# A change to a kernel

A Trainium2 kernel in raw Bass for eight cores. Each change is traced through the code before it is run; then its result is given, and at the end why.

## The inputs

The reference program's inputs, by name, type and shape, before any split over the cores:

~~~text
L0_attn_x: float32 [8, 2048, 1024]
L0_attn_Wq: float32 [1024, 1024]
L0_attn_Wk: float32 [1024, 1024]
L0_attn_Wv: float32 [1024, 1024]
L0_attn_Wo: float32 [1024, 1024]
L0_attn_gamma: float32 [1024]
L0_attn_beta: float32 [1024]
L0_attn_Wg1: float32 [1024, 64]
L0_attn_Wg2: float32 [64, 1024]
L0_ffn_W: float32 [1024, 1024]
L0_ffn_b: float32 [1024]
L0_ffn_lora_down: float32 [4, 100]
L0_ffn_lora_up: float32 [50, 4]
L0_ffn_down_aux: float32 [100, 1024]
L0_ffn_up_aux: float32 [1024, 50]
~~~

## The kernel

This version passes the check below. Parts that the changes do not touch are left out, as marked.

~~~python
import numpy as np
import ml_dtypes
import concourse.bass as bass
import concourse.mybir as mybir
from concourse.bass_utils import run_bass_kernel_spmd
F32 = mybir.dt.float32
BF16 = mybir.dt.bfloat16
I32 = mybir.dt.int32
AF = mybir.ActivationFunctionType
ALU = mybir.AluOpType
T = 2048
E = 1024
H = 16
DH = 64
CH = 128
NCH = T // CH
NPAIR = H // 2
NTILE = T // 128
TB = 256
NB = T // TB
EPS = 1e-5
NRING = 6
WQ, WK, WV, WF, WO = range(5)
BF = np.dtype(ml_dtypes.bfloat16)
def A(ten, row0, col0, dims, rowcount=None):
    stride = ten.shape[1]
    if rowcount is None:
        rowcount = ten.shape[0] - row0
    return bass.AP(ten, row0 * stride + col0, [[stride, rowcount]] + list(dims))
def _build_slopes(n):
    def po2(m):
        start = 2.0 ** (-(2.0 ** (-(np.log2(m) - 3))))
        return [start * start ** i for i in range(m)]
    if np.log2(n).is_integer():
        return po2(n)
    closest = 2 ** int(np.floor(np.log2(n)))
    return po2(closest) + _build_slopes(2 * closest)[0::2][: n - closest]
# ... lines 38 to 56 left out
    lamcols = np.zeros((128, H + NPAIR))
# ... lines 58 to 63 left out
        lamcols=lamcols.astype(BF).astype(np.float32), identb=np.eye(128, dtype=BF))
# ... lines 65 to 67 left out
    at = {i: [] for i in range(-1, n)}
# ... lines 69 to 116 left out
def four(kind, b):
    return [(kind, b, u) for u in range(4)]
def both(w):
    s = []
    for k in range(4):
        s += [("st", w, k, 1), ("st", w, k + 4, 0)]
    return s + [("st", w, k, 1) for k in range(4, 8)]
def make_steps():
# ... lines 125 to 130 left out
    s += [("st", WK, k, 0) for k in range(4)] + both(WK) + [("half",)]
    s += [("ld", WV, 0), ("ld", WV, 1), ("ld", WV, 2), ("ld", WV, 3), ("ld", WV, 4), ("xst", 4), ("xst", 5), ("xn", 4), ("xn", 5)]
    s += [("ld", WV, k) for k in range(5, 8)]
    s += [("lp",), ("lu", 0), ("lu", 1), ("st", WF, 0, 0), ("t1", 0), ("st", WF, 1, 0), ("t1", 1),
# ... lines 135 to 151 left out
    s += block_steps(1, four("V", 2) + four("O", 0) + four("F", 2))
    for b in range(2, NB - 3):
        s += block_steps(b, four("Q", b + 1) + four("O", b - 1) + four("F", b + 1) + four("K", b + 1)
                         + four("V", b + 1))
    for b in range(NB - 3, NB - 1):
        s += block_steps(b, four("Q", b + 1) + four("O", b - 1) + four("K", b + 1) + four("V", b + 1))
    b = NB - 1
    g, h = 2 * b, 2 * b + 1
    s += [("s", g, 0), ("F", b - 1, 0), ("s", g, 1), ("qkv", g), ("kt", g), ("F", b - 1, 1),
          ("sv", g), ("ost", g), ("gd", b, 0), ("s", h, 0), ("F", b - 1, 2), ("F", b - 1, 3),
          ("s", h, 1), ("gd", b, 1), ("kvm", g), ("O", b - 1, 0), ("no", g), ("O", b - 1, 1),
          ("qkv", h), ("sv", h), ("ost", h), ("O", b - 1, 2), ("nt", g), ("O", b - 1, 3), ("F", b, 0),
          ("y", g), ("no", h), ("F", b, 1), ("F", b, 2), ("nt", h), ("F", b, 3), ("y", h),
          ("OL", 0, 0), ("OL", 0, 1)] + [("OM", v) for v in range(4)]
    return s
def build():
    nc = bass.Bass("TRN2", target_bir_lowering=False)
    dx = nc.dram_tensor("x", [T, E], F32, kind="ExternalInput").ap()
    dxt = nc.dram_tensor("xt", [NB * 128, 2048], F32, kind="ExternalInput").ap()
    dws = [nc.dram_tensor(n, [E, E], F32, kind="ExternalInput").ap()
           for n in ("wq", "wk", "wv", "wt", "wo")]
    dwg1 = nc.dram_tensor("wg1", [128, 512], F32, kind="ExternalInput").ap()
    dwg2 = nc.dram_tensor("wg2", [128, 512], F32, kind="ExternalInput").ap()
    dcol = nc.dram_tensor("cols", [128, 48], F32, kind="ExternalInput").ap()
    ddaux = nc.dram_tensor("daux", [100, E + 64], F32, kind="ExternalInput").ap()
    duaux = nc.dram_tensor("uauxt", [50, E + 128], F32, kind="ExternalInput").ap()
    dmaskt = nc.dram_tensor("maskt", [128, H * CH], BF16, kind="ExternalInput").ap()
    dlamqb = nc.dram_tensor("lamqb", [128, 1024], BF16, kind="ExternalInput").ap()
    didb = nc.dram_tensor("identb", [128, 128], BF16, kind="ExternalInput").ap()
    dy = nc.dram_tensor("y", [NB * 128, 2048], F32, kind="ExternalOutput").ap()
    cur = 16768
    off = {}
    def mk(name, shape, dt, at=None):
        nonlocal cur
        size = shape[1] * (2 if dt == BF16 else 4)
        if at is None:
            cur = (cur + 63) // 64 * 64
            at = cur
            cur += size
        off[name] = at
        return nc.alloc_sbuf_tensor_at(name, shape, dt, offset=at)
    WS = [mk(n, [128, 8192], BF16) for n in ("WQ", "WK", "WV", "WF", "WO")]
    WG1 = mk("WG1", [128, 1024], BF16)
    WG2 = mk("WG2", [128, 512], BF16)
    RING = [mk(f"RING{i}", [128, 1024], F32) for i in range(NRING)]
    XN = [mk(f"XN{i}", [128, 1024], BF16) for i in range(2)]
    XNT = [mk(f"XNT{i}", [128, 2048], BF16) for i in range(3)]
    QT = [mk(f"QT{i}", [128, 2048], BF16) for i in range(3)]
    KT = [mk(f"KT{i}", [128, 2048], BF16) for i in range(2)]
    VO = [mk(f"VO{i}", [128, 2048], BF16) for i in range(2)]
    G = [mk(f"G{i}", [128, 2048], BF16) for i in range(2)]
    TH = mk("TH", [128, 2048], F32)
    UN = mk("UN", [128, 1024], BF16)
    YT = mk("YT", [128, 2048], BF16)
    SAB = mk("SAB", [128, 2048], BF16)
    QH = [mk(f"QH{i}", [128, 1024], BF16) for i in range(2)]
    KTM = mk("KTM", [128, 1024], BF16)
    KVS = [mk(f"KVS{i}", [128, 512], BF16) for i in range(2)]
    KVD = mk("KVD", [128, 512], BF16)
    ON = mk("ON", [128, 1024], BF16)
    SG = [mk(f"SG{i}", [128, 512], F32) for i in range(2)]
    MASKT = mk("MASKT", [128, 2048], BF16)
    LAMQB = mk("LAMQB", [128, 1024], BF16)
    LAMKB = mk("LAMKB", [128, 1024], BF16)
    LAMCB = mk("LAMCB", [128, 512], BF16)
    IDB = mk("IDB", [128, 128], BF16)
    WARM = mk("WARM", [128, 1], BF16)
    TD = [mk(f"TD{i}", [128, 512], BF16) for i in range(2)]
    U4 = mk("U4", [128, 1024], BF16)
    COLS = mk("COLS", [128, 48], F32)
    HALF = mk("HALF", [128, 16], F32)
    BSX = [mk(f"BSX{i}", [128, 12], F32) for i in range(2)]
    BSO = [mk(f"BSO{i}", [128, 12], F32) for i in range(2)]
    MVX = [mk(f"MVX{i}", [128, 2], F32) for i in range(2)]
    RSX = [mk(f"RSX{i}", [128, 1], F32) for i in range(2)]
    MVO = [mk(f"MVO{i}", [128, 2], F32) for i in range(2)]
    RSO = [mk(f"RSO{i}", [128, 2], F32) for i in range(2)]
    VEX = [mk(f"VEX{i}", [128, 1], F32) for i in range(2)]
    VEO = [mk(f"VEO{i}", [128, 1], F32) for i in range(2)]
    EXPO = mk("EXPO", [128, 1], F32)
    assert cur <= 229344, f"sbuf over budget: {cur}"
    DAUXB = mk("DAUXB", [100, 1088], BF16, at=off["YT"])
    UAUXB = mk("UAUXB", [50, 1152], BF16, at=off["SAB"])
    PR = [nc.alloc_psum_tensor(f"pr{i}", [128, 512], F32) for i in range(4)]
    PS = nc.alloc_psum_tensor("ps", [128, 1024], F32)
    PO = nc.alloc_psum_tensor("po", [128, 1024], F32)
    ABANK = [PS[:, 0:512], PS[:, 512:1024], PO[:, 0:512], PO[:, 512:1024]]
    def sem(name):
        return nc.alloc_semaphore(name)
# ... lines 241 to 243 left out
    s_last = sem("last_stored")
    s_id = sem("ident_loaded")
    s_c = sem("small_loaded")
    s_cols = sem("cols_loaded")
    s_m = sem("mask_loaded")
    s_half = sem("halves_ready")
    s_lam = sem("decays_spread")
    s_bst = sem("bn_stats_done")
    s_expo = sem("exponent_set")
# ... lines 253 to 263 left out
    s_u = sem("unit_summed")
    s_ua = sem("unit_stored_act")
    s_ud = sem("unit_stored_dve")
# ... lines 267 to 279 left out
    s_y = sem("y_ready")
    s_res = sem("residual_added")
    s_fin = sem("last_residual_added")
    STEPS = make_steps()
    LOADS = [("x", t) for t in range(8)]
# ... lines 285 to 288 left out
    RPOS = {e: n for n, e in enumerate(LOADS)}
    def loaded(e):
        return s_ring[RPOS[e] % NRING], 16 * (RPOS[e] // NRING + 1)
    def slot(e):
        return RING[RPOS[e] % NRING]
    TURNS = []
    for st in STEPS:
        if st[0] in ("Q", "K", "V", "F", "O", "OL", "OM", "lp", "lu", "t1", "xt", "kt", "nt", "kvm"):
# ... lines 297 to 299 left out
    TURN = {u: n for n, u in enumerate(TURNS)}
    OTHER = {"xt": s_xte, "kt": s_ktm, "nt": s_un, "kvm": s_kv}
    STREAM = {}
    for st in STEPS:
        if st[0] == "st" and st[2] == 7:
            STREAM[st] = [("st", "QKVF"[st[1]], st[3], u) for u in range(4)]
    SUM, EMPTIED = {}, {}
    na, nd, nu = 0, 0, 0
    for st in STEPS:
        for u in STREAM.get(st, [st + (0,), st + (1,)] if st[0] == "gd" else [st]):
            if u[0] in OTHER:
                EMPTIED[u] = (OTHER[u[0]], u[1] + 1 + (u == ("nt", NCH - 1)))
            elif u in TURN or st in STREAM:
                nu += 1
                SUM[u] = nu
                if u[0] in ("O", "OL", "OM"):
# ... lines 316 to 321 left out
    for st in STEPS:
# ... lines 323 to 329 left out
    def bank(u):
        return PR[TURN[u] % 4]
    def bank16(u):
        return PR[TURN[u] % 4][:].bitcast(BF16)
    def summed(u):
        return s_u, SUM[u]
    def bank_free(u):
        return EMPTIED[BEFORE[u]]
    def stored(kind, b, u):
        return EMPTIED.get((kind, b, u)) or EMPTIED[("st", kind, b, u)]
    WLOADS = [(w, k) for w in (WQ, WK, WF, WV, WO) for k in range(8)]
    def stream_bank(w, b, u):
        return PR[u][:] if b else ABANK[u]
    def sp_program(sp):
        def store(b, h):
            sp.wait_ge(s_res, 4 * b + 2 * h + 2)
            n = RPOS[("r", b, h)]
            sp.dma_start(out=dy[b * 128:(b + 1) * 128, h * 1024:(h + 1) * 1024],
                         in_=RING[n % NRING][:]).then_inc(s_out[n % NRING], 16)
        sp.dma_start(out=IDB[:], in_=didb).then_inc(s_id, 16)
        nout = [0] * NRING
        for n, e in enumerate(LOADS):
# ... lines 352 to 360 left out
            if e[0] == "x":
                if e[1] in (4, 6):
                    sp.wait_ge(s_w[{4: (WF, 2), 6: (WV, 7)}[e[1]]], 16)
                src = dx[e[1] * 128:(e[1] + 1) * 128, :]
            else:
                if e == ("r", 0, 0):
                    sp.wait_ge(s_w[(WO, 3)], 16)
                src = dxt[e[1] * 128:(e[1] + 1) * 128, e[2] * 1024:(e[2] + 1) * 1024]
            if e in (("x", 0), ("x", 1)):
                sp.dma_start(out=RING[i][:, 0:512], in_=src[:, 0:512]).then_inc(s_half_x[e[1]], 16)
                sp.dma_start(out=RING[i][:, 512:1024], in_=src[:, 512:1024]).then_inc(s_ring[i], 16)
            else:
                sp.dma_start(out=RING[i][:], in_=src).then_inc(s_ring[i], 16)
            if e == ("x", 3):
                sp.dma_start(out=COLS[:], in_=dcol).then_inc(s_cols, 16)
            if e == ("x", 5):
                sp.wait_ge(s_w[(WV, 4)], 16)
                for dst, src in ((LAMQB, dlamqb), (MASKT, dmaskt)):
                    sp.dma_start(out=dst[:], in_=src).then_inc(s_m, 16)
        for e in LOADS[-NRING:]:
            if e[0] == "r" and e[1] < NB - 1:
                store(e[1], e[2])
                nout[RPOS[e] % NRING] += 1
        b = NB - 1
        for u in range(2):
            sp.wait_ge(s_res, 4 * b + u + 1)
            sp.dma_start(out=bass.AP(dy.tensor, b * 128 * 2048 + u * 1024, [[2048, 128], [256, 4], [1, 128]]),
                         in_=A(slot(("r", b, u)), 0, 0, [[256, 4], [1, 128]])).then_inc(s_last, 16)
        for v in range(4):
            sp.wait_ge(s_fin, v + 1)
            sp.dma_start(
                out=bass.AP(dy.tensor, b * 128 * 2048 + v * 512 + 128, [[2048, 128], [256, 2], [1, 128]]),
                in_=A(slot(("r", b, v // 2)), 0, v % 2 * 512 + 128, [[256, 2], [1, 128]])).then_inc(s_last, 16)
        for i in range(NRING):
            if nout[i]:
                sp.wait_ge(s_out[i], 16 * nout[i])
        sp.wait_ge(s_last, 6 * 16)
    def dve_program(dve):
        nst = 0
        def mean_var(lo, hi, bst, mv, hi_loaded=None):
            nonlocal nst
            dve.bn_stats(out=bst[:, 0:6], in_=lo)
            if hi_loaded:
                dve.wait_ge(*hi_loaded)
            dve.bn_stats(out=bst[:, 6:12], in_=hi).then_inc(s_bst, 1)
            nst += 1
            dve.wait_ge(s_bst, nst)
            return dve.bn_aggr(out=mv[:], in_=bst[:])
        for st in STEPS:
# ... lines 410 to 438 left out
            elif kind == "half":
                dve.wait_ge(s_cols, 16)
                dve.tensor_scalar(out=HALF[:], in0=COLS[:, 8:24], scalar1=0.5, scalar2=None,
                                  op0=ALU.mult).then_inc(s_half, 1)
            elif kind == "s":
                g, w = st[1], st[2]
# ... lines 445 to 461 left out
            elif kind == "kvm":
# ... lines 463 to 465 left out
                dve.tensor_tensor(out=KVS[(g + 1) % 2][:], in0=KVD[:], in1=bank(st)[:],
                                  op=ALU.add).then_inc(s_kv, 1)
            elif kind == "y":
                g = st[1]
                b, c = g // 2, g % 2
                dve.wait_ge(s_un, g + 1)
                dve.wait_ge(*EMPTIED[("gd", b, 1, 1)])
                if b >= 1 and c == 0:
                    dve.wait_ge(*summed(("O", b - 1, 3)))
# ... lines 475 to 483 left out
            elif kind == "O":
                b, u = st[1], st[2]
                n = 4 * b + u
                dve.wait_ge(*summed(st))
                dve.wait_ge(*stored("F", b, u))
                if n >= 2:
                    dve.wait_ge(s_res, n - 1)
                dve.tensor_tensor(out=SG[n % 2][:], in0=bank(st)[:],
                                  in1=G[b % 2][:, u * 512:(u + 1) * 512],
                                  op=ALU.mult).then_inc(s_ud, 1)
            elif kind == "OL":
                c, u = st[1], st[2]
                n = 4 * (NB - 1) + 2 * c + u
                dve.wait_ge(*summed(st))
                dve.wait_ge(*stored("F", NB - 1, 2 * u + 1))
                dve.wait_ge(s_res, n - 1)
                dve.tensor_tensor(out=SG[n % 2][:], in0=bank(st)[:],
                                  in1=A(G[(NB - 1) % 2], 0, u * 1024 + c * 128, [[256, 4], [1, 128]]),
                                  op=ALU.mult).then_inc(s_ud, 1)
            elif kind == "OM":
                v = st[1]
                e = ("r", NB - 1, v // 2)
                part = SG[v % 2][:, v // 2 * 256:v // 2 * 256 + 256]
                dve.wait_ge(*summed(st))
                dve.wait_ge(*stored("F", NB - 1, v))
                dve.wait_ge(s_res, 4 * (NB - 1) + 1 + v % 2)
                dve.tensor_tensor(out=part, in0=bank(st)[:, 0:256],
                                  in1=A(G[(NB - 1) % 2], 0, v * 512 + 128, [[256, 2], [1, 128]]),
                                  op=ALU.mult).then_inc(s_ud, 1)
                dve.wait_ge(*EMPTIED[st])
                dve.wait_ge(*loaded(e))
                acc = A(slot(e), 0, v % 2 * 512 + 128, [[256, 2], [1, 128]])
                dve.tensor_tensor(out=acc, in0=acc,
                                  in1=A(SG[v % 2], 0, v // 2 * 256, [[128, 2], [1, 128]]),
                                  op=ALU.add).then_inc(s_fin, 1)
    def act_program(act):
        act.wait_ge(s_expo, 1)
        act.activation(out=WARM[:], in_=EXPO[:], func=AF.Silu)
        def ffn_out(b, u, psum, st):
            if b >= 2:
                act.wait_ge(*EMPTIED[("O", b - 2, u)])
            if b == 0 and u == 0:
                act.wait_ge(s_cols, 16)
            for i in range(2):
                oc = 2 * u + i
                ins = act.activation(out=G[b % 2][:, oc * 256:(oc + 1) * 256],
                                     in_=psum[:, i * 256:(i + 1) * 256],
                                     func=AF.Silu, bias=COLS[:, oc:oc + 1])
            ins.then_inc(s_ua, 1)
        for st in STEPS:
# ... lines 534 to 539 left out
            elif kind == "st" and st[2] == 7:
                w, b = st[1], st[3]
                for u in range(4):
# ... lines 543 to 546 left out
                    else:
                        act.activation(out=(QT, KT, VO)[w][b][:, u * 512:(u + 1) * 512],
                                       in_=stream_bank(w, b, u), func=AF.Silu).then_inc(s_ua, 1)
            elif kind == "lam":
                act.wait_ge(s_cols, 16)
                for out, col, n in ((LAMKB, 24, 16), (LAMCB, 40, 8)):
                    act.activation(out=A(out, 0, 0, [[64, n], [1, 64]]),
                                   in_=A(COLS, 0, col, [[1, n], [0, 64]]),
                                   func=AF.Copy).then_inc(s_lam, 1)
            elif kind == "lp":
                act.wait_ge(s_c, 4 * 16)
                act.wait_ge(*summed(st))
                act.activation(out=A(WG1, 0, 64, [[128, 8], [1, 64]]),
                               in_=A(bank(st), 0, 0, [[64, 8], [1, 64]]),
                               func=AF.Copy).then_inc(s_ua, 1)
            elif kind == "lu":
                act.wait_ge(*summed(st))
                act.activation(out=U4[:, st[1] * 512:(st[1] + 1) * 512],
                               in_=bank(st)[:], func=AF.Copy).then_inc(s_ua, 1)
            elif kind == "t1":
                b = st[1]
                act.wait_ge(*summed(st))
                act.activation(out=TD[b % 2][:, 0:256], in_=bank(st)[:, 0:256], func=AF.Copy)
                for r in range(2):
                    ins = act.activation(out=TD[b % 2][64 - 64 * r:128 - 64 * r, 256:512],
                                         in_=bank(st)[64 * r:64 * r + 64, 0:256], func=AF.Copy)
                ins.then_inc(s_ua, 1)
            elif kind == "gd":
                b, d = st[1], st[2]
                if b >= 1 and d == 0:
                    act.wait_ge(s_y, 2 * b)
                for r in range(2):
                    act.wait_ge(*summed(st + (r,)))
                    act.activation(out=A(TH, 0, (4 * d + r) * 256, [[512, 2], [1, 256]]),
                                   in_=A(bank(st + (r,)), 0, 0, [[256, 2], [1, 256]]),
# ... lines 582 to 622 left out
    def pe_program(pe):
        def transposes(st, src):
            for f in range(8):
                mm = pe.matmul(bank16(st)[:, f * 128:(f + 1) * 128], src(f), IDB[:],
                               start=(f == 0), stop=(f == 7), is_transpose=True)
            return mm
        def low_rank(b, u, bank0, bank1, last=False):
            for j in range(2):
                for r, out in ((0, bank0), (1, bank1)):
                    oc = 2 * (u + r) + j
                    mm = pe.matmul(out[:, j * 256:(j + 1) * 256],
                                   U4[64 * r:64 * r + 64, oc * 128:(oc + 1) * 128],
                                   TD[b % 2][64 * r:64 * r + 64, 256 - 256 * r:512 - 256 * r],
                                   start=(j == 0 and not last), stop=(j == 1 and last),
                                   tile_position=(64 * r, 0))
                    if j == 1 and last:
                        mm.then_inc(s_u, 1)
        for st in STEPS:
# ... lines 641 to 666 left out
            elif kind == "st":
# ... lines 668 to 674 left out
                for u in range(4):
                    if k == 0 and b == 1:
                        pe.wait_ge(*bank_free(("st", "QKVF"[w], b, u)))
                    elif k == 0 and w != WQ:
                        pe.wait_ge(*EMPTIED[("st", {WK: "Q", WF: "K", WV: "F"}[w], 0, u)])
                    if w == WV:
                        c, n = u // 2, u % 2
                        mm = pe.matmul(stream_bank(w, b, u),
                                       XNT[b][:, k * 256 + c * 128:k * 256 + (c + 1) * 128],
                                       WS[w][:, k * 1024 + n * 512:k * 1024 + (n + 1) * 512],
                                       start=(k == 0), stop=(k == 7))
                    else:
                        for j in range(2):
                            oc = 2 * u + j
                            mm = pe.matmul(stream_bank(w, b, u)[:, j * 256:(j + 1) * 256],
# ... lines 690 to 692 left out
                                           stop=(k == 7 and j == 1 and w != WF))
                    if k == 7 and w != WF:
                        mm.then_inc(s_u, 1)
                    elif k == 7 and u % 2 == 1:
                        if u == 1:
                            pe.wait_ge(*EMPTIED[("lu", 1)])
                            pe.wait_ge(*EMPTIED[("t1", b)])
                        low_rank(b, u - 1, stream_bank(w, b, u - 1), stream_bank(w, b, u), last=True)
            elif kind == "lp":
                pe.wait_ge(*bank_free(st))
                pe.wait_ge(s_c, 4 * 16)
                for k in range(8):
# ... lines 705 to 724 left out
            elif kind == "gd":
# ... lines 726 to 730 left out
                for i in range(2):
# ... lines 732 to 734 left out
                    m1 = pe.matmul(bank(u1)[:, i * 256:(i + 1) * 256],
                                   WG2[64:128, (2 * d + i) * 128:(2 * d + i + 1) * 128],
                                   TD[b % 2][64:128, 256:512],
                                   start=(i == 0), stop=(i == 1), tile_position=(64, 0))
                m0.then_inc(s_u, 1)
                m1.then_inc(s_u, 1)
            elif kind in ("Q", "K", "F", "O"):
                b, u = st[1], st[2]
                w = {"Q": WQ, "K": WK, "F": WF, "O": WO}[kind]
                src = YT if kind == "O" else XNT[b % 3]
                pe.wait_ge(*bank_free(st))
                if kind == "F" and u % 2 == 0:
                    if u == 0:
                        pe.wait_ge(*EMPTIED[("t1", b)])
                    pe.wait_ge(*bank_free((kind, b, u + 1)))
                    low_rank(b, u, bank(st), bank((kind, b, u + 1)))
                if kind == "O" and b == 0 and u == 0:
                    for k in range(8):
                        pe.wait_ge(s_w[(WO, k)], 16)
                if kind == "O" and u == 0:
                    pe.wait_ge(s_y, 2 * b + 2)
                if kind == "Q" and u == 0:
                    pe.wait_ge(s_xte, 2 * b + 2)
                for j in range(2):
                    oc = 2 * u + j
                    for k in range(8):
                        mm = pe.matmul(bank(st)[:, j * 256:(j + 1) * 256],
                                       WS[w][:, k * 1024 + oc * 128:k * 1024 + (oc + 1) * 128],
                                       src[:, k * 256:(k + 1) * 256],
                                       start=(j == 0 and k == 0 and kind != "F"),
                                       stop=(j == 1 and k == 7))
                mm.then_inc(s_u, 1)
            elif kind == "V":
                b, u = st[1], st[2]
                c, n = u // 2, u % 2
                pe.wait_ge(*bank_free(st))
                for k in range(8):
                    mm = pe.matmul(bank(st)[:],
                                   XNT[b % 3][:, k * 256 + c * 128:k * 256 + (c + 1) * 128],
                                   WS[WV][:, k * 1024 + n * 512:k * 1024 + (n + 1) * 512],
                                   start=(k == 0), stop=(k == 7))
                mm.then_inc(s_u, 1)
            elif kind in ("OL", "OM"):
                c = 0 if kind == "OL" else 1
                ocs = range(4 * st[2], 4 * st[2] + 4) if c == 0 else range(2 * st[1], 2 * st[1] + 2)
                pe.wait_ge(*bank_free(st))
                for k in range(8):
                    if k % 4 == 0:
                        pe.wait_ge(s_y, 2 * (NB - 1) + c + 1 + c * (k // 4))
                    for j, oc in enumerate(ocs):
                        mm = pe.matmul(bank(st)[:, j * 128:(j + 1) * 128],
                                       WS[WO][:, k * 1024 + oc * 128:k * 1024 + (oc + 1) * 128],
                                       YT[:, k * 256 + c * 128:k * 256 + (c + 1) * 128],
                                       start=(j == 0 and k == 0), stop=(oc == ocs[-1] and k == 7))
                mm.then_inc(s_u, 1)
            elif kind == "s":
                g, w = st[1], st[2]
                b, c = g // 2, g % 2
                pe.wait_ge(*stored("Q", b, 2 * w + 1))
                pe.wait_ge(*stored("K", b, 2 * w + 1))
                if g == 0 and w == 0:
# ... lines 796 to 835 left out
            elif kind == "kvm":
# ... lines 837 to 840 left out
                for p in range(8):
                    for r in range(2):
                        h = 2 * p + r
                        mm = pe.matmul(bank(st)[r * 64:(r + 1) * 64, p * 64:(p + 1) * 64],
                                       KTM[:, h * 64:(h + 1) * 64],
                                       VO[b % 2][:, c * 1024 + h * 64:c * 1024 + (h + 1) * 64],
                                       start=(p == 0), stop=(p == 7), tile_position=(0, 64 * r))
                mm.then_inc(s_kvm, 1)
    def pool_program(pool):
        pool.memset(KVS[0][:], 0.0).then_inc(s_kv0, 1)
        pool.memset(EXPO[:], -0.5).then_inc(s_expo, 1)
        pool.wait_ge(s_expo, 1)
        for st in STEPS:
# ... lines 854 to 915 left out
            elif kind == "O":
                b, u = st[1], st[2]
                n = 4 * b + u
                e = ("r", b, u // 2)
                pool.wait_ge(*EMPTIED[st])
                pool.wait_ge(*loaded(e))
                acc = slot(e)[:, (u % 2) * 512:(u % 2 + 1) * 512]
                pool.tensor_tensor(out=acc, in0=acc, in1=SG[n % 2][:],
                                   op=ALU.add).then_inc(s_res, 1)
            elif kind == "OL":
                c, u = st[1], st[2]
                n = 4 * (NB - 1) + 2 * c + u
                e = ("r", NB - 1, u)
                pool.wait_ge(*EMPTIED[st])
                pool.wait_ge(*loaded(e))
                acc = A(slot(e), 0, c * 128, [[256, 4], [1, 128]])
                pool.tensor_tensor(out=acc, in0=acc, in1=A(SG[n % 2], 0, 0, [[128, 4], [1, 128]]),
                                   op=ALU.add).then_inc(s_res, 1)
# ... lines 934 to 940 left out
_NC_CACHE = {}
def kernel(L0_attn_x, L0_attn_Wq, L0_attn_Wk, L0_attn_Wv, L0_attn_Wo,
# ... lines 943 to 948 left out
    cst = _consts()
    f32 = np.float32
    def cont(a):
        return np.ascontiguousarray(a, dtype=f32)
    def beside(aux, factor, times):
        z = np.zeros((aux.shape[0], 60), dtype=f32)
        return cont(np.concatenate([aux] + [factor, z] * times, axis=1))
    wg1 = np.asarray(L0_attn_Wg1, dtype=f32).reshape(8, 128, DH)
    wg2 = np.asarray(L0_attn_Wg2, dtype=f32).reshape(DH, 4, 2, 128)
    cols = np.concatenate([np.asarray(v, dtype=f32).reshape(8, 128).T
                           for v in (L0_ffn_b, L0_attn_gamma, L0_attn_beta)] + [cst["lamcols"]], axis=1)
    shared = {
# ... lines 961 to 967 left out
        "maskt": cst["maskt"], "lamqb": cst["lamqb"], "identb": cst["identb"],
    }
    xs = np.ascontiguousarray(np.asarray(L0_attn_x, dtype=f32))
    xt = np.ascontiguousarray(
        xs.reshape(8, NB, TB, 8, 128).transpose(0, 1, 4, 3, 2).reshape(8, NB * 128, 2048))
    in_maps = [dict(shared, x=xs[b], xt=xt[b]) for b in range(8)]
    res = run_bass_kernel_spmd(nc, in_maps, core_ids=list(range(8)))
    out = np.stack([np.asarray(res.results[b]["y"], dtype=f32) for b in range(8)])
    out = out.reshape(8, NB, 128, 8, TB).transpose(0, 1, 4, 3, 2).reshape(8, T, E)
    return np.ascontiguousarray(out)
~~~

## The check

Each version is built for the chip and then run in the instruction-level simulator with its race detector on. The run must end, and the outputs must be finite and agree with the reference within bounds. A version can fail by a data race, a semaphore race, a deadlock, NaN or inf, wrong values, a read of memory that it has not written, or a refusal by the build. The simulator fills memory that was never written with NaN and refuses most reads of bytes that still belong to an earlier tile.

## Change 1, to the kernel above

~~~diff
--- before.py
+++ after.py
@@ -128,7 +128,7 @@
     s += [("ld", WK, k) for k in range(8)] + [("small",)] + [("ld", WF, k) for k in range(8)]
     s += [("st", WQ, 0, 0), ("st", WQ, 1, 0), ("st", WQ, 2, 0), ("xt", 2), ("st", WQ, 3, 0), ("xt", 3)]
     s += [("st", WQ, 4, 0), ("st", WQ, 0, 1)] + both(WQ)[2:] + [("lam",)]
-    s += [("st", WK, k, 0) for k in range(4)] + both(WK) + [("half",)]
+    s += [("st", WK, k, 0) for k in range(4)] + both(WK) + [("half",), ("bias",)]
     s += [("ld", WV, 0), ("ld", WV, 1), ("ld", WV, 2), ("ld", WV, 3), ("ld", WV, 4), ("xst", 4), ("xst", 5), ("xn", 4), ("xn", 5)]
     s += [("ld", WV, k) for k in range(5, 8)]
     s += [("lp",), ("lu", 0), ("lu", 1), ("st", WF, 0, 0), ("t1", 0), ("st", WF, 1, 0), ("t1", 1),
@@ -160,25 +160,25 @@
     s += [("s", g, 0), ("F", b - 1, 0), ("s", g, 1), ("qkv", g), ("kt", g), ("F", b - 1, 1),
           ("sv", g), ("ost", g), ("gd", b, 0), ("s", h, 0), ("F", b - 1, 2), ("F", b - 1, 3),
           ("s", h, 1), ("gd", b, 1), ("kvm", g), ("O", b - 1, 0), ("no", g), ("O", b - 1, 1),
-          ("qkv", h), ("sv", h), ("ost", h), ("O", b - 1, 2), ("nt", g), ("O", b - 1, 3), ("F", b, 0),
-          ("y", g), ("no", h), ("F", b, 1), ("F", b, 2), ("nt", h), ("F", b, 3), ("y", h),
-          ("OL", 0, 0), ("OL", 0, 1)] + [("OM", v) for v in range(4)]
+          ("qkv", h), ("sv", h), ("ost", h), ("O", b - 1, 2), ("nt", g), ("O", b - 1, 3),
+          ("y", g), ("F", b, 0), ("F", b, 1), ("no", h), ("O", b, 0), ("O", b, 1), ("nt", h), ("y", h),
+          ("F", b, 2), ("F", b, 3)] + [("OM", v) for v in range(4)]
     return s
 def build():
     nc = bass.Bass("TRN2", target_bir_lowering=False)
     dx = nc.dram_tensor("x", [T, E], F32, kind="ExternalInput").ap()
-    dxt = nc.dram_tensor("xt", [NB * 128, 2048], F32, kind="ExternalInput").ap()
     dws = [nc.dram_tensor(n, [E, E], F32, kind="ExternalInput").ap()
            for n in ("wq", "wk", "wv", "wt", "wo")]
     dwg1 = nc.dram_tensor("wg1", [128, 512], F32, kind="ExternalInput").ap()
     dwg2 = nc.dram_tensor("wg2", [128, 512], F32, kind="ExternalInput").ap()
-    dcol = nc.dram_tensor("cols", [128, 48], F32, kind="ExternalInput").ap()
+    dcol = nc.dram_tensor("cols", [128, 40], F32, kind="ExternalInput").ap()
     ddaux = nc.dram_tensor("daux", [100, E + 64], F32, kind="ExternalInput").ap()
     duaux = nc.dram_tensor("uauxt", [50, E + 128], F32, kind="ExternalInput").ap()
+    dbias = nc.dram_tensor("bias", [2, E + 1], F32, kind="ExternalInput").ap()
     dmaskt = nc.dram_tensor("maskt", [128, H * CH], BF16, kind="ExternalInput").ap()
     dlamqb = nc.dram_tensor("lamqb", [128, 1024], BF16, kind="ExternalInput").ap()
     didb = nc.dram_tensor("identb", [128, 128], BF16, kind="ExternalInput").ap()
-    dy = nc.dram_tensor("y", [NB * 128, 2048], F32, kind="ExternalOutput").ap()
+    dy = nc.dram_tensor("y", [T, E], F32, kind="ExternalOutput").ap()
     cur = 16768
     off = {}
     def mk(name, shape, dt, at=None):
@@ -218,7 +218,7 @@
     WARM = mk("WARM", [128, 1], BF16)
     TD = [mk(f"TD{i}", [128, 512], BF16) for i in range(2)]
     U4 = mk("U4", [128, 1024], BF16)
-    COLS = mk("COLS", [128, 48], F32)
+    COLS = mk("COLS", [128, 40], F32)
     HALF = mk("HALF", [128, 16], F32)
     BSX = [mk(f"BSX{i}", [128, 12], F32) for i in range(2)]
     BSO = [mk(f"BSO{i}", [128, 12], F32) for i in range(2)]
@@ -231,6 +231,8 @@
     EXPO = mk("EXPO", [128, 1], F32)
     assert cur <= 229344, f"sbuf over budget: {cur}"
     DAUXB = mk("DAUXB", [100, 1088], BF16, at=off["YT"])
+    BROW = mk("BROW", [128, E + 1], F32, at=off["TH"])
+    BHI = mk("BHI", [128, E], BF16, at=off["TH"] + 4160)
     UAUXB = mk("UAUXB", [50, 1152], BF16, at=off["SAB"])
     PR = [nc.alloc_psum_tensor(f"pr{i}", [128, 512], F32) for i in range(4)]
     PS = nc.alloc_psum_tensor("ps", [128, 1024], F32)
@@ -246,6 +248,9 @@
     s_c = sem("small_loaded")
     s_cols = sem("cols_loaded")
     s_m = sem("mask_loaded")
+    s_brow = sem("bias_loaded")
+    s_bias = sem("bias_rows_ready")
+    s_one = sem("ones_set")
     s_half = sem("halves_ready")
     s_lam = sem("decays_spread")
     s_bst = sem("bn_stats_done")
@@ -293,7 +298,7 @@
         return RING[RPOS[e] % NRING]
     TURNS = []
     for st in STEPS:
-        if st[0] in ("Q", "K", "V", "F", "O", "OL", "OM", "lp", "lu", "t1", "xt", "kt", "nt", "kvm"):
+        if st[0] in ("Q", "K", "V", "F", "O", "OM", "lp", "lu", "t1", "xt", "kt", "nt", "kvm"):
             TURNS.append(st)
         elif st[0] == "gd":
             TURNS += [st + (0,), st + (1,)]
@@ -312,7 +317,7 @@
             elif u in TURN or st in STREAM:
                 nu += 1
                 SUM[u] = nu
-                if u[0] in ("O", "OL", "OM"):
+                if u[0] in ("O", "OM"):
                     nd += 1
                     EMPTIED[u] = (s_ud, nd)
                 else:
@@ -344,7 +349,7 @@
         def store(b, h):
             sp.wait_ge(s_res, 4 * b + 2 * h + 2)
             n = RPOS[("r", b, h)]
-            sp.dma_start(out=dy[b * 128:(b + 1) * 128, h * 1024:(h + 1) * 1024],
+            sp.dma_start(out=dy[(2 * b + h) * 128:(2 * b + h + 1) * 128, :],
                          in_=RING[n % NRING][:]).then_inc(s_out[n % NRING], 16)
         sp.dma_start(out=IDB[:], in_=didb).then_inc(s_id, 16)
         nout = [0] * NRING
@@ -365,7 +370,7 @@
             else:
                 if e == ("r", 0, 0):
                     sp.wait_ge(s_w[(WO, 3)], 16)
-                src = dxt[e[1] * 128:(e[1] + 1) * 128, e[2] * 1024:(e[2] + 1) * 1024]
+                src = dx[(2 * e[1] + e[2]) * 128:(2 * e[1] + e[2] + 1) * 128, :]
             if e in (("x", 0), ("x", 1)):
                 sp.dma_start(out=RING[i][:, 0:512], in_=src[:, 0:512]).then_inc(s_half_x[e[1]], 16)
                 sp.dma_start(out=RING[i][:, 512:1024], in_=src[:, 512:1024]).then_inc(s_ring[i], 16)
@@ -373,30 +378,29 @@
                 sp.dma_start(out=RING[i][:], in_=src).then_inc(s_ring[i], 16)
             if e == ("x", 3):
                 sp.dma_start(out=COLS[:], in_=dcol).then_inc(s_cols, 16)
+                for p in (32, 96):
+                    sp.dma_start(out=BROW[p:p + 2, :], in_=dbias).then_inc(s_brow, 16)
             if e == ("x", 5):
                 sp.wait_ge(s_w[(WV, 4)], 16)
                 for dst, src in ((LAMQB, dlamqb), (MASKT, dmaskt)):
                     sp.dma_start(out=dst[:], in_=src).then_inc(s_m, 16)
         for e in LOADS[-NRING:]:
-            if e[0] == "r" and e[1] < NB - 1:
+            if e[0] == "r" and e != ("r", NB - 1, 1):
                 store(e[1], e[2])
                 nout[RPOS[e] % NRING] += 1
-        b = NB - 1
-        for u in range(2):
-            sp.wait_ge(s_res, 4 * b + u + 1)
-            sp.dma_start(out=bass.AP(dy.tensor, b * 128 * 2048 + u * 1024, [[2048, 128], [256, 4], [1, 128]]),
-                         in_=A(slot(("r", b, u)), 0, 0, [[256, 4], [1, 128]])).then_inc(s_last, 16)
         for v in range(4):
             sp.wait_ge(s_fin, v + 1)
-            sp.dma_start(
-                out=bass.AP(dy.tensor, b * 128 * 2048 + v * 512 + 128, [[2048, 128], [256, 2], [1, 128]]),
-                in_=A(slot(("r", b, v // 2)), 0, v % 2 * 512 + 128, [[256, 2], [1, 128]])).then_inc(s_last, 16)
+            sp.dma_start(out=dy[T - 128:T, v * 256:(v + 1) * 256],
+                         in_=slot(("r", NB - 1, 1))[:, v * 256:(v + 1) * 256]).then_inc(s_last, 16)
         for i in range(NRING):
             if nout[i]:
                 sp.wait_ge(s_out[i], 16 * nout[i])
-        sp.wait_ge(s_last, 6 * 16)
+        sp.wait_ge(s_last, 4 * 16)
     def dve_program(dve):
         nst = 0
+        for i in range(2):
+            dve.memset(TD[i][96:128, 0:256], 1.0).then_inc(s_one, 1)
+            dve.memset(TD[i][32:64, 256:512], 1.0).then_inc(s_one, 1)
         def mean_var(lo, hi, bst, mv, hi_loaded=None):
             nonlocal nst
             dve.bn_stats(out=bst[:, 0:6], in_=lo)
@@ -436,9 +440,19 @@
                     dve.wait_ge(s_omv, g - 1)
                     dve.wait_ge(s_onm, g - 1)
                 mean_var(PO[:, 0:512], PO[:, 512:1024], BSO[g % 2], MVO[g % 2]).then_inc(s_omv, 1)
+            elif kind == "bias":
+                dve.wait_ge(s_brow, 2 * 16)
+                for p in (32, 96):
+                    dve.tensor_copy(out=BHI[p:p + 2, :], in_=BROW[p:p + 2, 0:E]).then_inc(s_bias, 1)
+                dve.wait_ge(*EMPTIED[("lu", 1)])
+                dve.wait_ge(s_bias, 2)
+                for p in (32, 96):
+                    dve.scalar_tensor_tensor(out=U4[p:p + 2, :], in0=BHI[p:p + 2, :],
+                                             scalar=BROW[p:p + 2, E:E + 1], in1=BROW[p:p + 2, 0:E],
+                                             op0=ALU.mult, op1=ALU.add).then_inc(s_bias, 1)
             elif kind == "half":
                 dve.wait_ge(s_cols, 16)
-                dve.tensor_scalar(out=HALF[:], in0=COLS[:, 8:24], scalar1=0.5, scalar2=None,
+                dve.tensor_scalar(out=HALF[:], in0=COLS[:, 0:16], scalar1=0.5, scalar2=None,
                                   op0=ALU.mult).then_inc(s_half, 1)
             elif kind == "s":
                 g, w = st[1], st[2]
@@ -470,8 +484,8 @@
                 b, c = g // 2, g % 2
                 dve.wait_ge(s_un, g + 1)
                 dve.wait_ge(*EMPTIED[("gd", b, 1, 1)])
-                if b >= 1 and c == 0:
-                    dve.wait_ge(*summed(("O", b - 1, 3)))
+                if b >= 1:
+                    dve.wait_ge(*summed(("O", b - 1, 2 * c + 1)))
                 for i in range(2 if g == NCH - 1 else 1):
                     n = 4 if g == NCH - 1 else 8
                     if i == 1:
@@ -491,45 +505,28 @@
                 dve.tensor_tensor(out=SG[n % 2][:], in0=bank(st)[:],
                                   in1=G[b % 2][:, u * 512:(u + 1) * 512],
                                   op=ALU.mult).then_inc(s_ud, 1)
-            elif kind == "OL":
-                c, u = st[1], st[2]
-                n = 4 * (NB - 1) + 2 * c + u
-                dve.wait_ge(*summed(st))
-                dve.wait_ge(*stored("F", NB - 1, 2 * u + 1))
-                dve.wait_ge(s_res, n - 1)
-                dve.tensor_tensor(out=SG[n % 2][:], in0=bank(st)[:],
-                                  in1=A(G[(NB - 1) % 2], 0, u * 1024 + c * 128, [[256, 4], [1, 128]]),
-                                  op=ALU.mult).then_inc(s_ud, 1)
             elif kind == "OM":
                 v = st[1]
-                e = ("r", NB - 1, v // 2)
+                e = ("r", NB - 1, 1)
                 part = SG[v % 2][:, v // 2 * 256:v // 2 * 256 + 256]
                 dve.wait_ge(*summed(st))
-                dve.wait_ge(*stored("F", NB - 1, v))
+                dve.wait_ge(*stored("F", NB - 1, 2 + v // 2))
                 dve.wait_ge(s_res, 4 * (NB - 1) + 1 + v % 2)
                 dve.tensor_tensor(out=part, in0=bank(st)[:, 0:256],
-                                  in1=A(G[(NB - 1) % 2], 0, v * 512 + 128, [[256, 2], [1, 128]]),
+                                  in1=G[(NB - 1) % 2][:, 1024 + v * 256:1024 + (v + 1) * 256],
                                   op=ALU.mult).then_inc(s_ud, 1)
                 dve.wait_ge(*EMPTIED[st])
                 dve.wait_ge(*loaded(e))
-                acc = A(slot(e), 0, v % 2 * 512 + 128, [[256, 2], [1, 128]])
-                dve.tensor_tensor(out=acc, in0=acc,
-                                  in1=A(SG[v % 2], 0, v // 2 * 256, [[128, 2], [1, 128]]),
-                                  op=ALU.add).then_inc(s_fin, 1)
+                acc = slot(e)[:, v * 256:(v + 1) * 256]
+                dve.tensor_tensor(out=acc, in0=acc, in1=part, op=ALU.add).then_inc(s_fin, 1)
     def act_program(act):
         act.wait_ge(s_expo, 1)
         act.activation(out=WARM[:], in_=EXPO[:], func=AF.Silu)
         def ffn_out(b, u, psum, st):
             if b >= 2:
                 act.wait_ge(*EMPTIED[("O", b - 2, u)])
-            if b == 0 and u == 0:
-                act.wait_ge(s_cols, 16)
-            for i in range(2):
-                oc = 2 * u + i
-                ins = act.activation(out=G[b % 2][:, oc * 256:(oc + 1) * 256],
-                                     in_=psum[:, i * 256:(i + 1) * 256],
-                                     func=AF.Silu, bias=COLS[:, oc:oc + 1])
-            ins.then_inc(s_ua, 1)
+            act.activation(out=G[b % 2][:, u * 512:(u + 1) * 512], in_=psum,
+                           func=AF.Silu).then_inc(s_ua, 1)
         for st in STEPS:
             kind = st[0]
             if kind == "xt":
@@ -549,7 +546,7 @@
                                        in_=stream_bank(w, b, u), func=AF.Silu).then_inc(s_ua, 1)
             elif kind == "lam":
                 act.wait_ge(s_cols, 16)
-                for out, col, n in ((LAMKB, 24, 16), (LAMCB, 40, 8)):
+                for out, col, n in ((LAMKB, 16, 16), (LAMCB, 32, 8)):
                     act.activation(out=A(out, 0, 0, [[64, n], [1, 64]]),
                                    in_=A(COLS, 0, col, [[1, n], [0, 64]]),
                                    func=AF.Copy).then_inc(s_lam, 1)
@@ -566,14 +563,15 @@
             elif kind == "t1":
                 b = st[1]
                 act.wait_ge(*summed(st))
-                act.activation(out=TD[b % 2][:, 0:256], in_=bank(st)[:, 0:256], func=AF.Copy)
-                for r in range(2):
-                    ins = act.activation(out=TD[b % 2][64 - 64 * r:128 - 64 * r, 256:512],
-                                         in_=bank(st)[64 * r:64 * r + 64, 0:256], func=AF.Copy)
+                act.activation(out=TD[b % 2][0:96, 0:256], in_=bank(st)[0:96, 0:256], func=AF.Copy)
+                act.activation(out=TD[b % 2][64:128, 256:512], in_=bank(st)[0:64, 0:256], func=AF.Copy)
+                ins = act.activation(out=TD[b % 2][0:32, 256:512], in_=bank(st)[64:96, 0:256], func=AF.Copy)
                 ins.then_inc(s_ua, 1)
             elif kind == "gd":
                 b, d = st[1], st[2]
-                if b >= 1 and d == 0:
+                if b == 0 and d == 0:
+                    act.wait_ge(s_bias, 4)
+                elif d == 0:
                     act.wait_ge(s_y, 2 * b)
                 for r in range(2):
                     act.wait_ge(*summed(st + (r,)))
@@ -627,16 +625,15 @@
                                start=(f == 0), stop=(f == 7), is_transpose=True)
             return mm
         def low_rank(b, u, bank0, bank1, last=False):
-            for j in range(2):
-                for r, out in ((0, bank0), (1, bank1)):
-                    oc = 2 * (u + r) + j
-                    mm = pe.matmul(out[:, j * 256:(j + 1) * 256],
-                                   U4[64 * r:64 * r + 64, oc * 128:(oc + 1) * 128],
-                                   TD[b % 2][64 * r:64 * r + 64, 256 - 256 * r:512 - 256 * r],
-                                   start=(j == 0 and not last), stop=(j == 1 and last),
-                                   tile_position=(64 * r, 0))
-                    if j == 1 and last:
-                        mm.then_inc(s_u, 1)
+            c = u // 2
+            for r, out in ((0, bank0), (1, bank1)):
+                mm = pe.matmul(out,
+                               TD[b % 2][64 * r:64 * r + 64,
+                                         256 - 256 * r + c * 128:256 - 256 * r + (c + 1) * 128],
+                               U4[64 * r:64 * r + 64, r * 512:(r + 1) * 512],
+                               start=not last, stop=last, tile_position=(64 * r, 0))
+                if last:
+                    mm.then_inc(s_u, 1)
         for st in STEPS:
             kind = st[0]
             if kind == "xt":
@@ -677,12 +674,12 @@
                         pe.wait_ge(*bank_free(("st", "QKVF"[w], b, u)))
                     elif k == 0 and w != WQ:
                         pe.wait_ge(*EMPTIED[("st", {WK: "Q", WF: "K", WV: "F"}[w], 0, u)])
-                    if w == WV:
+                    if w in (WV, WF):
                         c, n = u // 2, u % 2
                         mm = pe.matmul(stream_bank(w, b, u),
                                        XNT[b][:, k * 256 + c * 128:k * 256 + (c + 1) * 128],
                                        WS[w][:, k * 1024 + n * 512:k * 1024 + (n + 1) * 512],
-                                       start=(k == 0), stop=(k == 7))
+                                       start=(k == 0), stop=(k == 7 and w == WV))
                     else:
                         for j in range(2):
                             oc = 2 * u + j
@@ -690,12 +687,13 @@
                                            WS[w][:, k * 1024 + oc * 128:k * 1024 + (oc + 1) * 128],
                                            XNT[b][:, k * 256:(k + 1) * 256],
                                            start=(k == 0 and j == 0),
-                                           stop=(k == 7 and j == 1 and w != WF))
+                                           stop=(k == 7 and j == 1))
                     if k == 7 and w != WF:
                         mm.then_inc(s_u, 1)
                     elif k == 7 and u % 2 == 1:
                         if u == 1:
-                            pe.wait_ge(*EMPTIED[("lu", 1)])
+                            pe.wait_ge(s_bias, 4)
+                            pe.wait_ge(s_one, 4)
                             pe.wait_ge(*EMPTIED[("t1", b)])
                         low_rank(b, u - 1, stream_bank(w, b, u - 1), stream_bank(w, b, u), last=True)
             elif kind == "lp":
@@ -738,21 +736,32 @@
                                    start=(i == 0), stop=(i == 1), tile_position=(64, 0))
                 m0.then_inc(s_u, 1)
                 m1.then_inc(s_u, 1)
-            elif kind in ("Q", "K", "F", "O"):
+            elif kind in ("V", "F", "O"):
                 b, u = st[1], st[2]
-                w = {"Q": WQ, "K": WK, "F": WF, "O": WO}[kind]
+                c, n = u // 2, u % 2
+                w = {"V": WV, "F": WF, "O": WO}[kind]
                 src = YT if kind == "O" else XNT[b % 3]
                 pe.wait_ge(*bank_free(st))
                 if kind == "F" and u % 2 == 0:
                     if u == 0:
                         pe.wait_ge(*EMPTIED[("t1", b)])
                     pe.wait_ge(*bank_free((kind, b, u + 1)))
-                    low_rank(b, u, bank(st), bank((kind, b, u + 1)))
+                    low_rank(b, u, bank(st)[:], bank((kind, b, u + 1))[:])
                 if kind == "O" and b == 0 and u == 0:
                     for k in range(8):
                         pe.wait_ge(s_w[(WO, k)], 16)
-                if kind == "O" and u == 0:
-                    pe.wait_ge(s_y, 2 * b + 2)
+                if kind == "O" and n == 0:
+                    pe.wait_ge(s_y, 2 * b + c + 1)
+                for k in range(8):
+                    mm = pe.matmul(bank(st)[:],
+                                   src[:, k * 256 + c * 128:k * 256 + (c + 1) * 128],
+                                   WS[w][:, k * 1024 + n * 512:k * 1024 + (n + 1) * 512],
+                                   start=(k == 0 and kind != "F"), stop=(k == 7))
+                mm.then_inc(s_u, 1)
+            elif kind in ("Q", "K"):
+                b, u = st[1], st[2]
+                w = {"Q": WQ, "K": WK}[kind]
+                pe.wait_ge(*bank_free(st))
                 if kind == "Q" and u == 0:
                     pe.wait_ge(s_xte, 2 * b + 2)
                 for j in range(2):
@@ -760,32 +769,18 @@
                     for k in range(8):
                         mm = pe.matmul(bank(st)[:, j * 256:(j + 1) * 256],
                                        WS[w][:, k * 1024 + oc * 128:k * 1024 + (oc + 1) * 128],
-                                       src[:, k * 256:(k + 1) * 256],
-                                       start=(j == 0 and k == 0 and kind != "F"),
-                                       stop=(j == 1 and k == 7))
+                                       XNT[b % 3][:, k * 256:(k + 1) * 256],
+                                       start=(j == 0 and k == 0), stop=(j == 1 and k == 7))
                 mm.then_inc(s_u, 1)
-            elif kind == "V":
-                b, u = st[1], st[2]
-                c, n = u // 2, u % 2
-                pe.wait_ge(*bank_free(st))
-                for k in range(8):
-                    mm = pe.matmul(bank(st)[:],
-                                   XNT[b % 3][:, k * 256 + c * 128:k * 256 + (c + 1) * 128],
-                                   WS[WV][:, k * 1024 + n * 512:k * 1024 + (n + 1) * 512],
-                                   start=(k == 0), stop=(k == 7))
-                mm.then_inc(s_u, 1)
-            elif kind in ("OL", "OM"):
-                c = 0 if kind == "OL" else 1
-                ocs = range(4 * st[2], 4 * st[2] + 4) if c == 0 else range(2 * st[1], 2 * st[1] + 2)
+            elif kind == "OM":
+                v = st[1]
                 pe.wait_ge(*bank_free(st))
                 for k in range(8):
                     if k % 4 == 0:
-                        pe.wait_ge(s_y, 2 * (NB - 1) + c + 1 + c * (k // 4))
-                    for j, oc in enumerate(ocs):
-                        mm = pe.matmul(bank(st)[:, j * 128:(j + 1) * 128],
-                                       WS[WO][:, k * 1024 + oc * 128:k * 1024 + (oc + 1) * 128],
-                                       YT[:, k * 256 + c * 128:k * 256 + (c + 1) * 128],
-                                       start=(j == 0 and k == 0), stop=(oc == ocs[-1] and k == 7))
+                        pe.wait_ge(s_y, 2 * NB + k // 4)
+                    mm = pe.matmul(bank(st)[:, 0:256], YT[:, k * 256 + 128:k * 256 + 256],
+                                   WS[WO][:, k * 1024 + v * 256:k * 1024 + (v + 1) * 256],
+                                   start=(k == 0), stop=(k == 7))
                 mm.then_inc(s_u, 1)
             elif kind == "s":
                 g, w = st[1], st[2]
@@ -922,15 +917,6 @@
                 acc = slot(e)[:, (u % 2) * 512:(u % 2 + 1) * 512]
                 pool.tensor_tensor(out=acc, in0=acc, in1=SG[n % 2][:],
                                    op=ALU.add).then_inc(s_res, 1)
-            elif kind == "OL":
-                c, u = st[1], st[2]
-                n = 4 * (NB - 1) + 2 * c + u
-                e = ("r", NB - 1, u)
-                pool.wait_ge(*EMPTIED[st])
-                pool.wait_ge(*loaded(e))
-                acc = A(slot(e), 0, c * 128, [[256, 4], [1, 128]])
-                pool.tensor_tensor(out=acc, in0=acc, in1=A(SG[n % 2], 0, 0, [[128, 4], [1, 128]]),
-                                   op=ALU.add).then_inc(s_res, 1)
     with nc.Block() as block:
         block.sync(sp_program)
         block.gpsimd(pool_program)
@@ -956,7 +942,7 @@
     wg1 = np.asarray(L0_attn_Wg1, dtype=f32).reshape(8, 128, DH)
     wg2 = np.asarray(L0_attn_Wg2, dtype=f32).reshape(DH, 4, 2, 128)
     cols = np.concatenate([np.asarray(v, dtype=f32).reshape(8, 128).T
-                           for v in (L0_ffn_b, L0_attn_gamma, L0_attn_beta)] + [cst["lamcols"]], axis=1)
+                           for v in (L0_attn_gamma, L0_attn_beta)] + [cst["lamcols"]], axis=1)
     shared = {
         "wq": cont(L0_attn_Wq), "wk": cont(L0_attn_Wk), "wv": cont(L0_attn_Wv),
         "wt": cont(np.asarray(L0_ffn_W, dtype=f32).T), "wo": cont(L0_attn_Wo),
@@ -965,13 +951,12 @@
         "cols": cont(cols),
         "daux": beside(np.asarray(L0_ffn_down_aux, dtype=f32), np.asarray(L0_ffn_lora_down, dtype=f32).T, 1),
         "uauxt": beside(np.asarray(L0_ffn_up_aux, dtype=f32).T, np.asarray(L0_ffn_lora_up, dtype=f32), 2),
+        "bias": cont(np.stack([np.concatenate([np.asarray(L0_ffn_b, dtype=f32).reshape(-1), [i]])
+                               for i in (0.0, -1.0)])),
         "maskt": cst["maskt"], "lamqb": cst["lamqb"], "identb": cst["identb"],
     }
     xs = np.ascontiguousarray(np.asarray(L0_attn_x, dtype=f32))
-    xt = np.ascontiguousarray(
-        xs.reshape(8, NB, TB, 8, 128).transpose(0, 1, 4, 3, 2).reshape(8, NB * 128, 2048))
-    in_maps = [dict(shared, x=xs[b], xt=xt[b]) for b in range(8)]
+    in_maps = [dict(shared, x=xs[b]) for b in range(8)]
     res = run_bass_kernel_spmd(nc, in_maps, core_ids=list(range(8)))
     out = np.stack([np.asarray(res.results[b]["y"], dtype=f32) for b in range(8)])
-    out = out.reshape(8, NB, 128, 8, TB).transpose(0, 1, 4, 3, 2).reshape(8, T, E)
     return np.ascontiguousarray(out)
~~~

### Trace

1. Hunks in order.
 - Steps: adds `("bias",)` after `("half",)`. The last block is reordered, and `OL` becomes `O` of block 7.
 - DRAM: `xt` goes, `cols` shrinks to 40 columns, `bias` [2,1025] appears, `y` becomes [T,E].
 - SBUF: `COLS` is narrower; `BROW` and `BHI` are laid over `TH`.
 - Semaphores: `s_brow`, `s_bias`, `s_one`.
 - SP: residual loads and stores go by token rows; two `BROW` DMAs; the last stores are reshaped.
 - DVE: ones in `TD`, the `bias` step, column shift, `y` waits, `OM`.
 - ACT: `ffn_out` without bias, `lam` columns, `t1` partitions, a `gd` wait.
 - PE: F and O produce [tokens, features]; `low_rank` has its operands swapped.
 - Pool drops `OL`; the host code follows.

2. Space. `TH` holds 2048*4 = 8192 bytes. `BROW` takes 1025*4 = 4100 and `BHI` starts at 4160 with 2048 bytes, ending at 6208. Both fit and do not overlap. Both are made with `at=`, so `cur` only shrinks by the narrower `COLS`.

3. Can `gd` write `TH` while the bias rows are in use? Order: SP DMAs `BROW` (+16 twice); DVE does `dve.wait_ge(s_brow, 2 * 16)`, the full total of both. Two copies bring `s_bias` to 2, DVE waits 2, then two `scalar_tensor_tensor` bring it to 4. ACT's first `gd` has `if b == 0 and d == 0: act.wait_ge(s_bias, 4)`. All reads are finished by then. The wait of 2 can be met only by the two copies, since the later increments sit behind it.

4. Operands of the bias step. Partitions 32:34 and 96:98 are used for in0, scalar, in1 and out alike, so both SBUF inputs start in one quadrant; the Trainium skill's VectorE page names differing start quadrants as the dangerous form. Row p has factor 0.0: U4 = bf16(B). Row p+1 has -1.0: U4 = B - bf16(B). Their sum restores the bias closely. Each read row of `BHI` and `BROW` was written first.

5. Does the bias overwrite live `U4` rows? `beside(..., 2)` gives factor columns 0:4, 60 zeros, again 4 and 60 zeros; `lora_up` fills only the first four of each 64. `lu` therefore leaves rows 4:64 and 68:128 zero. DVE writes after `dve.wait_ge(*EMPTIED[("lu", 1)])`, and that ACT count includes `lu` 0. Rows 34:64 and 98:128 remain zero, so ones opposite them add nothing.

6. Ones in `TD`. `low_rank` reads `TD[0:64, 256:512]` for r=0 and `TD[64:128, 0:256]` for r=1. The memsets cover [32:64, 256:512] and [96:128, 0:256] of both buffers. `t1` now writes [0:96, 0:256], [64:128, 256:512] and [0:32, 256:512]. The memset areas are disjoint from these, and the six areas together cover the buffer. `gd` reads [64:128, 256:512] and, for its other row tile, presumably the copy at 0:64; both receive bank rows 0:64. PE waits `s_one` 4 before the first `low_rank`. Ranges starting at 32 and 96 span 32 partitions each.

7. Does DVE's wait for `lu` 1 close a cycle? DVE stops at `bias`, before `xst` 4 and 5. `lu` 1 needs PE's `lp`, `lu`, their banks and the small weights. The banks' preceding users are the K stream of b=1, emptied by ACT's `(QT, KT, VO)` copy. `small` comes in the steps ahead of the WF loads. `BROW` is sent after `("x", 3)`, whose ring slot is one of the first six uses. Nothing printed on PE or ACT up to `lu` 1 needs `xst` 4. The engine of `xn` 4 is in left-out lines; Pool sets `EXPO`, but that does not show it. A cycle would need `xn` on ACT or PE, and no printed line puts it there. Pool waiting on `xst` 4 would only delay WV 5..7, which `lu` does not use.

8. `low_rank` shapes. u=0: c=0, lhsT `TD[0:64, 256:384]`, rhs `U4[0:64, 0:512]`; r=1: `TD[64:128, 0:128]` with `U4[64:128, 512:1024]`. u=2: c=1, columns 384:512 and 128:256. Output is 128 by 512 fp32, exactly one bank. The two row tiles write different banks. Streams: `start` at k=0, `stop=(k == 7 and w == WV)` leaves F open, then `stop=last`, with s_u raised for u-1 then u as `SUM` numbers them. Elsewhere `start=not last` opens the group and k=0 does not restart it. Each bank has one group, so no second flag clears its bits.

9. `ffn_out` now passes `in_=psum` unsliced. The stream form is an AP. Its block-F caller is left out and might hand over a bare tensor; no printed line shows this, so nothing rests on it. Count stays at one `s_ua` per call. The removed `s_cols` wait guarded only the bias read, which is gone.

10. Meaning of F and O. u maps to c=u//2, n=u%2. G columns u*512 match bank O u. Pool adds to `("r", b, u // 2)` at (u%2)*512, and SP loads rows (2b+c)*128, storing the same rows. WF and WO are [in, out], so they serve as moving operand with the same k*1024 layout.

11. `YT` hazards. O at n==0 waits `2 * b + c + 1`, exactly y's half c. y now waits `summed(("O", b - 1, 2 * c + 1))`, the last reader of that half; the even half no longer waits for O 3, which reads c=1 only. `s_y` ends at 17: y 15 increments twice, and OM waits 16 and 17.

12. Last block banks, with F0 as turn 0: F0 0, F1 1, O0 2, O1 3, nt h 0, F2 1, F3 2, OM0 3, OM1 0, OM2 1, OM3 2. F1 needs O(6,2), which DVE empties before y g. nt h needs F0 (ACT). F2 at once needs F1 and O0. OM0 needs O1; OM1 needs nt h (`s_un` 17); OM2 and OM3 need F2 and F3. Every predecessor is earlier on its engine. DVE O0 needs s_res 27 and O1 28, Pool's O(6,2) and O(6,3). No cycle.

13. End counts. `s_res` reaches 30 after O(7,1); `store(7,0)` waits 28+2 = 30. OM v=0 and 1 wait 29 and 30, when Pool has finished reading SG[0] and SG[1]; v=2,3 write the other 256 columns. G columns 1024+v*256 match `stored("F", 7, 2 + v // 2)`. DVE waits `EMPTIED[st]` before rereading `part`. Four stores of 256 columns follow `s_fin` 1..4, and `s_last` is 64.

14. Columns: gamma and beta at 0:16, decays at 16:32 and 32:40, total 40; `HALF` and `lam` agree.

15. No fault found. The riskiest new access is the `U4` and `TH` overlay, closed by DVE's wait on `("lu", 1)` and the `s_bias` 4 waits on PE and ACT. What remains open is the unseen placement of `xn` and the unseen `ffn_out` caller. The forecast is a pass.

Verdict before the run: it passes the check (chance of passing: 83 in 100).

### Result

The version passed the check. It also gave the right result on a Trainium2 chip.

## Why change 1 passed

A near version failed with a data race:

~~~text
RaceCondition: Serialization hazard (Pool instruction with Q7 core 6 writing SBUF partitions 96-111 then Pool instruction with Q7 core 0 writing SBUF partitions 96-111): the earlier instruction is Pool instruction #6 and engine Pool is only synchronized with Pool instructions through #4 when the current instruction issues; two Q7 cores both reading, or both writing, the same 16 SBUF partitions at the same time can corrupt data and hang the Pool engine (seen on trn2 hardware). Make the Pool engine wait for the earlier instruction's completion before it issues the current one.
Earlier instruction:
[cut]
~~~

From that version to this one:

~~~diff
--- before.py
+++ after.py
@@ -129,8 +129,8 @@
     s += [("st", WQ, 0, 0), ("st", WQ, 1, 0), ("st", WQ, 2, 0), ("xt", 2), ("st", WQ, 3, 0), ("xt", 3)]
     s += [("st", WQ, 4, 0), ("st", WQ, 0, 1)] + both(WQ)[2:] + [("lam",)]
-    s += [("st", WK, k, 0) for k in range(4)] + both(WK) + [("half",)]
+    s += [("st", WK, k, 0) for k in range(4)] + both(WK) + [("half",), ("bias",)]
     s += [("ld", WV, 0), ("ld", WV, 1), ("ld", WV, 2), ("ld", WV, 3), ("ld", WV, 4), ("xst", 4), ("xst", 5), ("xn", 4), ("xn", 5)]
     s += [("ld", WV, k) for k in range(5, 8)]
-    s += [("lp",), ("lu", 0), ("lu", 1), ("bias",), ("st", WF, 0, 0), ("t1", 0), ("st", WF, 1, 0), ("t1", 1),
+    s += [("lp",), ("lu", 0), ("lu", 1), ("st", WF, 0, 0), ("t1", 0), ("st", WF, 1, 0), ("t1", 1),
           ("st", WF, 2, 0), ("st", WF, 3, 0)]
     s += both(WF)
@@ -399,4 +399,7 @@
     def dve_program(dve):
         nst = 0
+        for i in range(2):
+            dve.memset(TD[i][96:128, 0:256], 1.0).then_inc(s_one, 1)
+            dve.memset(TD[i][32:64, 256:512], 1.0).then_inc(s_one, 1)
         def mean_var(lo, hi, bst, mv, hi_loaded=None):
             nonlocal nst
@@ -842,7 +845,4 @@
         pool.memset(KVS[0][:], 0.0).then_inc(s_kv0, 1)
         pool.memset(EXPO[:], -0.5).then_inc(s_expo, 1)
-        for i in range(2):
-            pool.memset(TD[i][96:128, 0:256], 1.0).then_inc(s_one, 1)
-            pool.memset(TD[i][32:64, 256:512], 1.0).then_inc(s_one, 1)
         pool.wait_ge(s_expo, 1)
         for st in STEPS:
~~~

The version passes because no Pool instruction writes the new ones in `TD`. The riskiest choice was which engine sets them: `dve.memset(TD[i][96:128, 0:256], 1.0)` and its partner run on VectorE, which has no Q7 cores, and PE waits `s_one` 4 before using them.

In the near version Pool issued the same four memsets directly after `pool.memset(KVS[0][:], 0.0)` and `pool.memset(EXPO[:], -0.5)`, with `pool.wait_ge(s_expo, 1)` only after the loop. `EXPO` covers 128 partitions from 0, so core 6 writes 96-111. `TD[0][96:128, 0:256]` starts at 96, and cores count from there, so core 0 writes 96-111.

The message reports exactly that: core 6, then core 0, with Pool synchronized only through #4 when #6 is the earlier instruction. Likely #6 is the `EXPO` memset and the later one the first `TD` memset; the names are cut.

The rule, that two cores must not both write the same 16 partitions without a completion wait, comes from the message. The Trainium skill's GPSIMD page adds that consecutive Pool instructions are no barrier between cores. In this version the `EXPO` memset is followed at once by `pool.wait_ge(s_expo, 1)`.

The trace in hindsight. The pass was reached by checking `TD` coverage and order in step 6, with the overlay of `U4` and `TH` in steps 3 to 5. Step 6 never weighs which engine writes the ones, the point on which the near version failed.

Two steps are false in a detail. Step 2 says `cur` "only shrinks by the narrower `COLS`"; `mk` rounds each start up to 64 bytes, so 160 bytes take the same 192 as before and `cur` ends unchanged, and the space verdict stands. Step 6 says "the six areas together cover the buffer"; there are five per buffer: two memset areas and three `t1` areas, and they do cover it.

Step 7 rested on left-out lines for `xn` 4 and for Pool's part in the WV loads, step 9 on the block-F caller of `ffn_out`, and step 6 guessed with "presumably" at the second `gd` row tile. The simulator pass and the chip result settle these: no hang, no refusal, right values.

To carry over. When a change adds memsets over part of the partitions, check the issuing engine: on Pool, count Q7 cores from each operand's start partition and look for a completion wait after a neighbouring full-width write.
